# Re-timed prologue steps, last pipelined row block peeled out of the scalar and vector loops, and a staggered final epilogue

A Trainium2 kernel in raw Bass, reviewed for correctness before it was run.

## The reference

~~~python
import numpy as np
import jax
import jax.numpy as jnp
def _softmax(x, axis=-1):
    return jax.nn.softmax(x, axis=axis)
def _gelu(x):
    return jax.nn.gelu(x, approximate=True)
def _silu(x):
    return jax.nn.silu(x)
def _sigmoid(x):
    return jax.nn.sigmoid(x)
def _layernorm(x, axis=-1, eps=1e-05):
    m = jnp.mean(x, axis=axis, keepdims=True)
    v = jnp.var(x, axis=axis, keepdims=True)
    return (x - m) / jnp.sqrt(v + eps)
def _scatter_add(tgt, idx, src, axis=0):
    return tgt.at[idx].add(src)
def _segment_sum(src, seg, n):
    return jax.ops.segment_sum(src, seg, n)
kernel_name = 'mk_adj_resnorm_d1_adj_r2_368dfd'
def setup_inputs(seed: int=0):
    np.random.seed(seed)
    _w = jnp.asarray
    def _rec_inputs():
        import jax
        import jax.numpy as jnp
        _gk = jax.random.key(seed)
        x = -0.0005963 + 1.001 * jax.random.normal(jax.random.fold_in(_gk, 1), (2048, 256), jnp.float32)
        _a = jax.random.bernoulli(jax.random.fold_in(_gk, 2), 0.0078125, (2048, 2048))
        _a = jnp.logical_or(_a, jnp.swapaxes(_a, -1, -2))
        _a = jnp.logical_or(_a, jnp.eye(2048, dtype=bool))
        _af = _a.astype(jnp.float32)
        adj = _af
        return (x, adj)
    x, adj = _rec_inputs()
    def _L0_gnn_setup():
        import jax, jax.numpy as jnp
        import numpy as np
        N = 3072
        D_IN = 256
        D_OUT = 256
        DENSITY = 0.005
        key = jax.random.key(seed)
        ks = jax.random.split(key, 12)
        x = jax.random.normal(ks[0], (N, D_IN), dtype=jnp.float32)
        adj_a = (jax.random.uniform(ks[1], (N, N)) < DENSITY).astype(jnp.float32)
        adj_b = (jax.random.uniform(ks[2], (N, N)) < DENSITY).astype(jnp.float32)
        W_sa = jax.random.normal(ks[3], (D_IN, D_OUT), dtype=jnp.float32) * (1.414 / np.sqrt(D_IN + D_OUT))
        a_sa = jax.random.normal(ks[4], (1, 2 * D_OUT), dtype=jnp.float32) * (1.414 / np.sqrt(1 + 2 * D_OUT))
        stdv = 1.0 / np.sqrt(D_OUT)
        W_gcnb = jax.random.uniform(ks[5], (D_IN, D_OUT), minval=-stdv, maxval=stdv, dtype=jnp.float32)
        b_gcnb = jax.random.uniform(ks[6], (D_OUT,), minval=-stdv, maxval=stdv, dtype=jnp.float32)
        s = 1.0 / np.sqrt(2 * D_IN)
        Wa = jax.random.uniform(ks[7], (1, 2 * D_IN), minval=-s, maxval=s, dtype=jnp.float32)
        ba = jax.random.uniform(ks[8], (1,), minval=-s, maxval=s, dtype=jnp.float32)
        Wb = jax.random.uniform(ks[9], (1, 2 * D_IN), minval=-s, maxval=s, dtype=jnp.float32)
        bb = jax.random.uniform(ks[10], (1,), minval=-s, maxval=s, dtype=jnp.float32)
        return {'x': x, 'adj_a': adj_a, 'adj_b': adj_b, 'W_sa': W_sa, 'a_sa': a_sa, 'W_gcnb': W_gcnb, 'b_gcnb': b_gcnb, 'Wa': Wa, 'ba': ba, 'Wb': Wb, 'bb': bb}
    _L0_gnn_all = _L0_gnn_setup()
    _L0_gnn_in = {k: v for k, v in _L0_gnn_all.items() if k in ('W_sa', 'a_sa', 'W_gcnb', 'b_gcnb', 'Wa', 'ba', 'Wb', 'bb')}
    del _L0_gnn_all
    return {'x': x, 'adj': adj, 'L0_gnn_W_sa': _L0_gnn_in['W_sa'], 'L0_gnn_a_sa': _L0_gnn_in['a_sa'], 'L0_gnn_W_gcnb': _L0_gnn_in['W_gcnb'], 'L0_gnn_b_gcnb': _L0_gnn_in['b_gcnb'], 'L0_gnn_Wa': _L0_gnn_in['Wa'], 'L0_gnn_ba': _L0_gnn_in['ba'], 'L0_gnn_Wb': _L0_gnn_in['Wb'], 'L0_gnn_bb': _L0_gnn_in['bb']}
def reference(x, adj, L0_gnn_W_sa, L0_gnn_a_sa, L0_gnn_W_gcnb, L0_gnn_b_gcnb, L0_gnn_Wa, L0_gnn_ba, L0_gnn_Wb, L0_gnn_bb):
    import jax
    import jax.numpy as jnp
    def _L0_gnn_ref(x, adj_a, adj_b, W_sa, a_sa, W_gcnb, b_gcnb, Wa, ba, Wb, bb):
        import jax, jax.numpy as jnp
        import numpy as np
        N = 3072
        D_IN = 256
        D_OUT = 256
        DENSITY = 0.005
        type_sum_a = adj_a @ x
        type_sum_b = adj_b @ x
        attn_a = jax.nn.sigmoid(jnp.concatenate([type_sum_a, x], axis=1) @ Wa.T + ba)
        attn_b = jax.nn.sigmoid(jnp.concatenate([type_sum_b, x], axis=1) @ Wb.T + bb)
        h = x @ W_sa
        Hd = h.shape[1]
        s_left = h @ a_sa[0, :Hd]
        s_right = h @ a_sa[0, Hd:]
        scores = s_left[:, None] + s_right[None, :]
        e = jnp.where(adj_a != 0, jnp.exp(-jax.nn.leaky_relu(scores, 0.01)), 0.0)
        attn = e / (jnp.sum(e, axis=1, keepdims=True) + 1e-05)
        x_a = attn @ h
        x_b = adj_b @ (x @ W_gcnb) + b_gcnb
        return jax.nn.sigmoid(attn_a * x_a + attn_b * x_b)
    x = _layernorm(x + _L0_gnn_ref(x, adj, adj, L0_gnn_W_sa, L0_gnn_a_sa, L0_gnn_W_gcnb, L0_gnn_b_gcnb, L0_gnn_Wa, L0_gnn_ba, L0_gnn_Wb, L0_gnn_bb), axis=-1)
    return x
_drawn_inputs = setup_inputs
def setup_inputs(seed=0):
    import zlib
    import numpy as np
    out = dict(_drawn_inputs(seed))
    spreads = {}
    factors = {'L0_gnn_a_sa': 5.401, 'L0_gnn_b_gcnb': 8.0, 'L0_gnn_Wa': 4.394}
    for name, (base, spread) in spreads.items():
        noise = np.random.default_rng([zlib.crc32(name.encode()), seed]).standard_normal(out[name].shape)
        drawn = base * np.exp(spread * noise) if base else spread * noise
        out[name] = jnp.asarray(drawn.astype(out[name].dtype))
    for name, factor in factors.items():
        out[name] = (out[name] * factor).astype(out[name].dtype)
    return out
~~~

## The kernel before

This version passed the check below.

~~~python
from contextlib import ExitStack
import math
import concourse.bass as bass
from concourse import mybir
F32 = mybir.dt.float32
F16 = mybir.dt.float16
BF16 = mybir.dt.bfloat16
ALU = mybir.AluOpType
ACT = mybir.ActivationFunctionType
AX = mybir.AxisListType
MAXABS = bass.bass_isa.ReduceOp.absmax
MAX = bass.bass_isa.ReduceOp.max
P = 128
N = 2048
D = 256
KT = D // P
JT = N // P
IB = 512
NB = N // IB
IT = IB // P
GJ = 4
NG = JT // GJ
RC = 2 * D + 4
HC = D + 1
G0 = D + 2
GC = D + 2
ST = 8
SF = 8
LEAK = 0.01
EPS_SUM = 1e-5
EPS_VAR = 1e-5
S6_AFTER = 3
RELU_AT = (6, 9)
CAST_AT = (7, 10)
LOW_AT = (8, 11)
PRE = len(RELU_AT)
TAIL = 6
FSHIFT = 14 * math.log(2.0)
XTOP = 2.0 ** 14
RDOWN = 2.0 ** -21
BIG = 1e30
TINY = 1e-30
UNSCALE = 1.0 / (XTOP * XTOP * RDOWN)
def graph_layer(nc, xT, xrows, adjT, w_rhs, w_small, w_saT, a_cols, b_row, gate_bias, expo, out):
    with ExitStack() as ctx:
        def sb(name, shape, dt):
            return ctx.enter_context(nc.sbuf_tensor(name, shape, dt))
        def psum(name):
            return ctx.enter_context(nc.psum_tensor(name, [P, 512], F32))
        def sem(name):
            return ctx.enter_context(nc.semaphore(name))
        x_t = sb("x_t", [P, KT, N], F32)
        x_parts = sb("x_parts", [P, 2, KT * N], F16)
        x_hi, x_lo = x_parts[:, 0, :], x_parts[:, 1, :]
        w_f = sb("w_f", [P, KT, 2 * D], F32)
        w_hi = sb("w_hi", [P, KT, 2 * D], F16)
        w_lo = sb("w_lo", [P, KT, 2 * D], F16)
        w6 = sb("w6", [P, KT, 6], F32)
        wsat = sb("wsat", [P, KT, D], F32)
        acols = sb("acols", [P, KT, 2], F32)
        ones = sb("ones", [P, P], F32)
        vl_wide = sb("vl_wide", [P, KT, P], F32)
        peaks_x = sb("peaks_x", [P, NB], F32)
        peak_x = sb("peak_x", [P, 1], F32)
        peaks_w = sb("peaks_w", [P, 2], F32)
        peak_w = sb("peak_w", [P, 2], F32)
        top_x = sb("top_x", [P, 1], F32)
        top_w = sb("top_w", [P, 2], F32)
        inv_x = sb("inv_x", [P, 1], F32)
        inv_w = sb("inv_w", [P, 2], F32)
        scale_x = sb("scale_x", [P, 1], F32)
        scale_w = sb("scale_w", [P, 2], F32)
        w6_hi = sb("w6_hi", [P, KT, 6], F16)
        w6_lo = sb("w6_lo", [P, KT, 6], F16)
        unscale6 = sb("unscale6", [P, 1], F32)
        unscale = sb("unscale", [P, 1], F32)
        rscale = sb("rscale", [P, 1], F32)
        s6 = sb("s6", [P, JT, 6], F32)
        nsr = sb("nsr", [P, JT], F32)
        nsr_top = sb("nsr_top", [P, 1], F32)
        shift = sb("shift", [P, 1], F32)
        expo_f = sb("expo_f", [P, JT], F32)
        expo_q = sb("expo_q", [P, 1], F32)
        q = sb("q", [P, JT], F32)
        q_un = sb("q_un", [P, JT], F32)
        zc = sb("zc", [P, JT, 2], F32)
        zbias = sb("zbias", [P, 2], F32)
        bg = sb("bg", [P, D], F32)
        halfpow = sb("halfpow", [P, IT], F32)
        u_f = sb("u_f", [P, JT, 2], F32)
        sl_wide = sb("sl_wide", [P, N], F32)
        adj = sb("adj", [P, NB * JT * IB], F16)
        miss = sb("miss", [P, 2, GJ * IB], BF16)
        f_32 = sb("f_32", [P, SF, IB], F32)
        f_hi = sb("f_hi", [P, ST, IB], F16)
        f_lo = sb("f_lo", [P, ST, IB], F16)
        r_hi = sb("r_hi", [P, JT, RC], F16)
        r_lo = sb("r_lo", [P, JT, RC], F16)
        x_r = sb("x_r", [P, JT, D], F32)
        mix_a, mix_b, mix_c, th = (x_t[:, k, h * IT * D:(h + 1) * IT * D].rearrange("p (t d) -> p t d", t=IT)
                                   for k in range(KT) for h in range(2))
        late = x_parts[:].rearrange("p a b -> p (a b)").bitcast(F32)
        res = late[:, 0:IT * D].rearrange("p (t d) -> p t d", t=IT)
        att_s = late[:, IT * D:IT * (D + GC)].rearrange("p (t d) -> p t d", t=IT)
        gcn_s = late[:, IT * (D + GC):IT * (D + 2 * GC)].rearrange("p (t d) -> p t d", t=IT)
        z = sb("z", [P, IT, 2], F32)
        th_z = sb("th_z", [P, IT, 2], F32)
        gate = sb("gate", [P, IT, 2], F32)
        den = sb("den", [P, IT], F32)
        rden = sb("rden", [P, IT], F32)
        alpha = sb("alpha", [P, IT], F32)
        alpha2 = sb("alpha2", [P, IT], F32)
        beta = sb("beta", [P, IT], F32)
        stats = sb("stats", [P, IT, 6], F32)
        mean2 = sb("mean2", [P, IT], F32)
        spread = sb("spread", [P, IT], F32)
        diff = sb("diff", [P, IT], F32)
        diff2 = sb("diff2", [P, IT], F32)
        mean = sb("mean", [P, IT], F32)
        var_in = sb("var_in", [P, IT], F32)
        mv = sb("mv", [P, IT, 2], F32)
        var_eps = sb("var_eps", [P, IT], F32)
        rstd = sb("rstd", [P, IT], F32)
        nmr = sb("nmr", [P, IT], F32)
        att = [psum(f"att{i}") for i in range(IT)]
        gcn = [psum(f"gcn{i}") for i in range(IT)]
        v_loaded = sem("v_loaded")
        w_loaded = sem("w_loaded")
        misc_loaded = sem("misc_loaded")
        x_loaded = [sem(f"x_loaded{c}") for c in range(NB)]
        peak_parts = sem("peak_parts")
        rows_loaded = sem("rows_loaded")
        adj_dma = [sem(f"adj_dma{i}") for i in range(4)]
        adj_ready = sem("adj_ready")
        ones_set = sem("ones_set")
        v_done = sem("v_done")
        v_copied = sem("v_copied")
        vl_set = sem("vl_set")
        s6_done = sem("s6_done")
        s6_copied = sem("s6_copied")
        sl_done = sem("sl_done")
        sl_copied = sem("sl_copied")
        peak_w_done = sem("peak_w_done")
        peak_x_done = sem("peak_x_done")
        top_w_done = sem("top_w_done")
        top_x_done = sem("top_x_done")
        dve_step = sem("dve_step")
        scale_w_set = sem("scale_w_set")
        scale_x_set = sem("scale_x_set")
        w6_split = sem("w6_split")
        nsr_top_done = sem("nsr_top_done")
        shift_done = sem("shift_done")
        expo_set = sem("expo_set")
        q_done = sem("q_done")
        wh_done = sem("wh_done")
        w_split = sem("w_split")
        xh_done = sem("xh_done")
        xl_done = sem("xl_done")
        r_done = sem("r_done")
        rh_done = sem("rh_done")
        rl_done = sem("rl_done")
        r_cols = sem("r_cols")
        miss_set = sem("miss_set")
        relu_done = sem("relu_done")
        f32_done = sem("f32_done")
        fh_done = sem("fh_done")
        fl_done = sem("fl_done")
        sums_done = sem("sums_done")
        unit_used = sem("unit_used")
        att_out = sem("att_out")
        gcn_out = sem("gcn_out")
        z_set = sem("z_set")
        thz_done = sem("thz_done")
        gate_set = sem("gate_set")
        mixa_done = sem("mixa_done")
        mixc_done = sem("mixc_done")
        th_done = sem("th_done")
        var_set = sem("var_set")
        rstd_done = sem("rstd_done")
        norm_set = sem("norm_set")
        half_added = sem("half_added")
        mixb_done = sem("mixb_done")
        res_done = sem("res_done")
        stats_done = sem("stats_done")
        res_out = sem("res_out")
        stored = sem("stored")
        block = ctx.enter_context(nc.Block())
        x_hi3 = x_hi.rearrange("p (k i) -> p k i", k=KT)
        x_lo3 = x_lo.rearrange("p (k i) -> p k i", k=KT)
        r_banks = [*att, *gcn[2:]]
        def r_bank(t):
            return r_banks[t % len(r_banks)][:].rearrange("p (h d) -> p h d", h=2)
        def halves(r, t):
            return r[:, t, 0:2 * G0].rearrange("p (h d) -> p h d", h=2)[:, :, 0:D]
        def wait_sums(eng, b, it):
            if it == IT - 1 and not isinstance(b, int):
                eng.wait_ge(unit_used, b * JT + JT)
            else:
                eng.wait_ge(sums_done, b * (IT - 1) + it + 1)
        @block.sync
        def _(sp):
            for c in range(NB):
                sp.dma_start(x_t[:, :, c * IB:(c + 1) * IB], xT[:, :, c * IB:(c + 1) * IB]).then_inc(x_loaded[c], 16)
                if c == 0:
                    sp.dma_start(wsat[:], w_saT).then_inc(v_loaded, 16)
                    sp.dma_start(acols[:], a_cols).then_inc(v_loaded, 16)
                    sp.dma_start(w6[:, :, 0:4], w_small).then_inc(v_loaded, 16)
                    sp.dma_start(w_f[:], w_rhs).then_inc(w_loaded, 16)
            sp.dma_start(zbias[:], gate_bias.partition_broadcast(P)).then_inc(misc_loaded, 16)
            sp.dma_start(bg[:], b_row.partition_broadcast(P)).then_inc(misc_loaded, 16)
            sp.dma_start(halfpow[:], expo.partition_broadcast(P)).then_inc(misc_loaded, 16)
            sp.wait_ge(adj_ready, NG)
            sp.dma_start(x_r[:], xrows).then_inc(rows_loaded, 16)
            with sp.Fori(0, NB - 1) as b:
                sp.wait_ge(res_out, b * IT + IT)
                sp.dma_start(out[:, bass.ds(b * IT, IT), :],
                             x_r[:, bass.ds(b * IT, IT), :]).then_inc(stored, 16)
            for m in range(JT - IT, JT):
                sp.wait_ge(res_out, m + 1)
                sp.dma_start(out[:, m, :], x_r[:, m, :]).then_inc(stored, 16)
            sp.wait_ge(stored, (NB - 1 + IT) * 16)
        @block.gpsimd
        def _(pool):
            def load_adj(n):
                pool.dma_start(adj[:, n * GJ * IB:(n + 1) * GJ * IB],
                               adjT[:, n * GJ * IB:(n + 1) * GJ * IB]).then_inc(adj_dma[n % 4], 16)
            def landed(n):
                pool.wait_ge(adj_dma[n % 4], 16 * (n // 4 + 1))
                pool.sem_inc(adj_ready, 1)
            pool.wait_ge(peak_w_done, 1)
            nc.gpsimd.partition_all_reduce(top_w[:], peak_w[:], P, MAXABS).then_inc(top_w_done, 1)
            pool.wait_ge(x_loaded[NB - 1], 16)
            load_adj(0)
            pool.wait_ge(peak_x_done, 1)
            nc.gpsimd.partition_all_reduce(top_x[:], peak_x[:], P, MAXABS).then_inc(top_x_done, 1)
            load_adj(1)
            landed(0)
            pool.wait_ge(nsr_top_done, 1)
            nc.gpsimd.partition_all_reduce(shift[:], nsr_top[:], P, MAX).then_inc(shift_done, 1)
            load_adj(2)
            load_adj(3)
            for n in range(4, NB * NG):
                load_adj(n)
                landed(n - 3)
            for n in range(NB * NG - 3, NB * NG):
                landed(n)
            pool.wait_ge(misc_loaded, 16 * 3)
            with pool.Fori(0, NB - 1) as b:
                pool.wait_ge(var_set, b + 1)
                nc.gpsimd.tensor_tensor(rstd[:], var_eps[:], halfpow[:], ALU.pow).then_inc(rstd_done, 1)
            for it in range(IT):
                pool.wait_ge(var_set, NB + it)
                nc.gpsimd.tensor_tensor(rstd[:, it:it + 1], var_eps[:, it:it + 1], halfpow[:, it:it + 1],
                                        ALU.pow).then_inc(rstd_done, 1)
        @block.scalar
        def _(act):
            def exp_f(p, h, jt):
                act.wait_ge(relu_done, 2 * p + h + 1)
                nc.scalar.activation(f_32[:, jt % SF, :], f_32[:, jt % SF, :], ACT.Exp,
                                     bias=expo_f[:, jt:jt + 1], scale=-(1.0 - LEAK)).then_inc(f32_done, 1)
            def cast_f(p, jt):
                act.wait_ge(f32_done, 2 * p + 2)
                if not isinstance(p, int) or 2 * p >= ST:
                    act.wait_ge(unit_used, 2 * p - ST + 2)
                nc.scalar.copy(f_hi[:, jt % ST:jt % ST + 2, :], f_32[:, jt % SF:jt % SF + 2, :])\
                  .then_inc(fh_done, 1)
            def pair(p, jt):
                exp_f(p, 0, jt)
                exp_f(p, 1, jt + 1)
                if not isinstance(p, int) or p > PRE:
                    cast_f(p - 1, (jt - 2) % JT)
            def sl_copy(c):
                act.wait_ge(sl_done, c + 1)
                nc.scalar.copy(sl_wide[:, c * IB:(c + 1) * IB], att[c][:]).then_inc(sl_copied, 1)
            def x_high(c):
                nc.scalar.activation(x_hi3[:, :, c * IB:(c + 1) * IB], x_t[:, :, c * IB:(c + 1) * IB], ACT.Copy,
                                     scale=scale_x[:]).then_inc(xh_done, 1)
            act.wait_ge(v_done, 1)
            nc.scalar.copy(w6[:, :, 4:6], gcn[0][:, 0:2 * KT].rearrange("p (k c) -> p k c", k=KT))\
              .then_inc(v_copied, 1)
            act.wait_ge(scale_w_set, 1)
            for k in range(KT):
                nc.scalar.activation(w_hi[:, k, :], w_f[:, k, :], ACT.Copy,
                                     scale=scale_w[:, 0:1]).then_inc(wh_done, 1)
            sl_copy(0)
            sl_copy(1)
            act.wait_ge(scale_x_set, 1)
            x_high(0)
            x_high(1)
            sl_copy(2)
            sl_copy(3)
            x_high(2)
            x_high(3)
            for t in range(JT):
                act.wait_ge(r_done, t + 1)
                nc.scalar.activation(halves(r_hi, t), r_bank(t), ACT.Copy, scale=RDOWN).then_inc(rh_done, 1)
                if t == S6_AFTER + 2:
                    act.wait_ge(expo_set, 1)
                    nc.scalar.activation(q[:], s6[:, :, 4], ACT.Exp, bias=expo_q[:], scale=-LEAK).then_inc(q_done, 1)
                if t in RELU_AT:
                    exp_f(RELU_AT.index(t), 0, 2 * RELU_AT.index(t))
                    exp_f(RELU_AT.index(t), 1, 2 * RELU_AT.index(t) + 1)
                if t in CAST_AT:
                    cast_f(CAST_AT.index(t), 2 * CAST_AT.index(t))
            for p in range(PRE, JT // 2):
                pair(p, 2 * p)
                if p < IT + PRE:
                    g = p - PRE
                    act.wait_ge(rows_loaded, 16)
                    nc.scalar.activation(x_r[:, g * IT:(g + 1) * IT, :], x_r[:, g * IT:(g + 1) * IT, :],
                                         ACT.Copy, bias=0.5).then_inc(half_added, 1)
            def sums_copy(b):
                for it in range(IT):
                    wait_sums(act, b, it)
                    nc.scalar.copy(gcn_s[:, it, :], gcn[it][:, 0:GC]).then_inc(gcn_out, 1)
                    nc.scalar.copy(att_s[:, it, 0:HC], att[it][:, 0:HC]).then_inc(att_out, 1)
            def normalise(b):
                act.wait_ge(norm_set, b + 1)
                for it in range(IT):
                    nc.scalar.activation(x_r[:, bass.ds(b * IT + it, 1), :], res[:, it, :], ACT.Identity,
                                         scale=rstd[:, it:it + 1], bias=nmr[:, it:it + 1]).then_inc(res_out, 1)
            def tanh_gates(b):
                act.wait_ge(z_set, b + 1)
                nc.scalar.activation(th_z[:], z[:], ACT.Tanh, scale=0.5).then_inc(thz_done, 1)
            def gated_bias(it, gates):
                act.wait_ge(gate_set, gates)
                nc.scalar.activation(mix_a[:, it, :], bg[:], ACT.Copy,
                                     scale=gate[:, it, 1:2]).then_inc(mixa_done, 1)
            def tanh_mix(b, it):
                act.wait_ge(mixc_done, b * IT + it + 1)
                nc.scalar.activation(th[:, it, :], mix_c[:, it, :], ACT.Tanh, scale=0.5).then_inc(th_done, 1)
            act.wait_ge(misc_loaded, 16 * 3)
            with act.Fori(1, NB) as b:
                for h in range(JT // 2):
                    pair(b * (JT // 2) + h, 2 * h)
                    if h == 2:
                        sums_copy(b - 1)
                    if h == 3:
                        tanh_gates(b - 1)
                        gated_bias(0, b)
                        gated_bias(1, b)
                    if h == 4:
                        gated_bias(2, b)
                        gated_bias(3, b)
                        tanh_mix(b - 1, 0)
                    if h == 5:
                        tanh_mix(b - 1, 1)
                        tanh_mix(b - 1, 2)
                    if h == 6:
                        tanh_mix(b - 1, 3)
                    if h == 7:
                        normalise(b - 1)
            cast_f(NB * JT // 2 - 1, JT - 2)
            for it in range(IT):
                act.wait_ge(z_set, NB + it)
                nc.scalar.activation(th_z[:, it, :], z[:, it, :], ACT.Tanh, scale=0.5).then_inc(thz_done, 1)
                gated_bias(it, NB + it)
                tanh_mix(NB - 1, it)
        @block.vector
        def _(dve):
            chain = [0]
            def link(ins):
                chain[0] += 1
                ins.then_inc(dve_step, 1)
                dve.wait_ge(dve_step, chain[0])
            def missing(b, g):
                dve.wait_ge(adj_ready, b * NG + g + 1)
                nc.vector.tensor_scalar(miss[:, g % 2, :], adj[:, bass.ds((b * NG + g) * GJ * IB, GJ * IB)],
                                        0.0, BIG, ALU.is_equal, ALU.mult).then_inc(miss_set, 1)
            def masked_relu(n, b, jt):
                dve.wait_ge(miss_set, b * NG + jt // GJ + 1)
                nc.vector.scalar_tensor_tensor(
                    out=f_32[:, jt % SF, :], in0=sl_wide[:, bass.ds(b * IB, IB)], scalar=s6[:, jt, 5:6],
                    in1=miss[:, (jt // GJ) % 2, (jt % GJ) * IB:(jt % GJ + 1) * IB],
                    op0=ALU.add, op1=ALU.max).then_inc(relu_done, 1)
            def low_part(p, jt):
                dve.wait_ge(fh_done, p + 1)
                if not isinstance(p, int) or 2 * p >= ST:
                    dve.wait_ge(unit_used, 2 * p - ST + 2)
                nc.vector.tensor_tensor(f_lo[:, jt % ST:jt % ST + 2, :], f_32[:, jt % SF:jt % SF + 2, :],
                                        f_hi[:, jt % ST:jt % ST + 2, :], ALU.subtract).then_inc(fl_done, 1)
            def relus(p, b, jt):
                if jt % GJ == 0:
                    missing(b, jt // GJ)
                masked_relu(2 * p, b, jt)
                masked_relu(2 * p + 1, b, jt + 1)
            def pair(p, b, jt):
                relus(p, b, jt)
                if not isinstance(p, int) or p >= PRE + 2:
                    low_part(p - 2, (jt - 4) % JT)
            def x_low(c):
                dve.wait_ge(xh_done, c + 1)
                nc.vector.scalar_tensor_tensor(
                    out=x_lo3[:, :, c * IB:(c + 1) * IB], in0=x_t[:, :, c * IB:(c + 1) * IB],
                    scalar=scale_x[:], in1=x_hi3[:, :, c * IB:(c + 1) * IB],
                    op0=ALU.mult, op1=ALU.subtract).then_inc(xl_done, 1)
            nc.vector.memset(ones[:], 1.0).then_inc(ones_set, 1)
            nc.vector.memset(r_hi[:, :, D:D + 2], 1.0).then_inc(r_cols, 1)
            dve.wait_ge(ones_set, 1)
            def peak_of_x(c):
                dve.wait_ge(x_loaded[c], 16)
                nc.vector.tensor_reduce(peaks_x[:, c:c + 1], x_t[:, :, c * IB:(c + 1) * IB], AX.XY, ALU.max,
                                        apply_absolute_value=True).then_inc(peak_parts, 1)
            peak_of_x(0)
            dve.wait_ge(v_copied, 1)
            for k in range(KT):
                nc.vector.tensor_scalar(vl_wide[:, k, :], ones[:], w6[:, k, 4:5], None,
                                        ALU.mult).then_inc(vl_set, 1)
            nc.vector.tensor_reduce(peaks_w[:, 1:2], w6[:], AX.XY, ALU.max, apply_absolute_value=True)
            dve.wait_ge(w_loaded, 16)
            link(nc.vector.tensor_reduce(peaks_w[:, 0:1], w_f[:], AX.XY, ALU.max, apply_absolute_value=True))
            nc.vector.tensor_tensor(peak_w[:, 0:1], peaks_w[:, 0:1], peaks_w[:, 1:2], ALU.max)
            nc.vector.tensor_scalar(peak_w[:, 1:2], peaks_w[:, 1:2], TINY, None, ALU.max).then_inc(peak_w_done, 1)
            peak_of_x(1)
            dve.wait_ge(top_w_done, 1)
            link(nc.vector.tensor_scalar(top_w[:, 0:1], top_w[:, 0:1], TINY, None, ALU.max))
            link(nc.vector.reciprocal(inv_w[:], top_w[:]))
            nc.vector.tensor_scalar(scale_w[:], inv_w[:], XTOP, None, ALU.mult).then_inc(scale_w_set, 1)
            peak_of_x(2)
            peak_of_x(3)
            dve.wait_ge(peak_parts, NB)
            link(nc.vector.tensor_reduce(peaks_x[:, 0:1], peaks_x[:], AX.X, ALU.max))
            nc.vector.tensor_scalar(peak_x[:], peaks_x[:, 0:1], TINY, None, ALU.max).then_inc(peak_x_done, 1)
            for k in range(KT):
                dve.wait_ge(wh_done, k + 1)
                nc.vector.scalar_tensor_tensor(out=w_lo[:, k, :], in0=w_f[:, k, :], scalar=scale_w[:, 0:1],
                                               in1=w_hi[:, k, :], op0=ALU.mult,
                                               op1=ALU.subtract).then_inc(w_split, 1)
            dve.wait_ge(scale_w_set, 1)
            link(nc.vector.tensor_scalar(w6_hi[:], w6[:], scale_w[:, 1:2], None, ALU.mult))
            nc.vector.scalar_tensor_tensor(out=w6_lo[:], in0=w6[:], scalar=scale_w[:, 1:2], in1=w6_hi[:],
                                           op0=ALU.mult, op1=ALU.subtract).then_inc(w6_split, 1)
            dve.wait_ge(top_x_done, 1)
            link(nc.vector.reciprocal(inv_x[:], top_x[:]))
            nc.vector.tensor_scalar(scale_x[:], inv_x[:], XTOP, None, ALU.mult).then_inc(scale_x_set, 1)
            nc.vector.tensor_scalar(unscale[:], top_x[:], top_w[:, 0:1], UNSCALE, ALU.mult, ALU.mult)
            nc.vector.tensor_scalar(unscale6[:], top_x[:], top_w[:, 1:2], 1.0 / (XTOP * XTOP), ALU.mult, ALU.mult)
            dve.wait_ge(scale_x_set, 1)
            link(nc.vector.tensor_scalar(rscale[:], scale_x[:], scale_w[:, 0:1], RDOWN, ALU.mult, ALU.mult))
            for c in range(NB):
                x_low(c)
            def small_columns():
                dve.wait_ge(s6_done, 1)
                nc.vector.tensor_scalar(s6[:], gcn[1][:, 0:JT * 6].rearrange("p (t c) -> p t c", t=JT),
                                        unscale6[:], None, ALU.mult).then_inc(s6_copied, 1)
                dve.wait_ge(s6_copied, 1)
                link(nc.vector.tensor_scalar(nsr[:], s6[:, :, 5], -LEAK, None, ALU.mult))
                nc.vector.tensor_reduce(nsr_top[:], nsr[:], AX.X, ALU.max).then_inc(nsr_top_done, 1)
                link(nc.vector.tensor_scalar(u_f[:], s6[:, :, 0:2], rscale[:], None, ALU.mult))
                link(nc.vector.tensor_copy(r_hi[:, :, G0 + D:G0 + D + 2], u_f[:]))
                nc.vector.tensor_tensor(r_lo[:, :, G0 + D:G0 + D + 2], u_f[:], r_hi[:, :, G0 + D:G0 + D + 2],
                                        ALU.subtract).then_inc(r_cols, 1)
                dve.wait_ge(misc_loaded, 16 * 3)
                for c in range(2):
                    nc.vector.tensor_scalar(zc[:, :, c], s6[:, :, 2 + c], zbias[:, c:c + 1], None, ALU.add)
            def exponents():
                dve.wait_ge(shift_done, 1)
                nc.vector.tensor_scalar(expo_q[:], shift[:], -FSHIFT, None, ALU.add)
                nc.vector.tensor_scalar(expo_f[:], nsr[:], shift[:], FSHIFT, ALU.subtract, ALU.add)\
                  .then_inc(expo_set, 1)
            dve.wait_ge(sl_copied, 1)
            for t in range(JT):
                dve.wait_ge(rh_done, t + 1)
                nc.vector.scalar_tensor_tensor(
                    out=halves(r_lo, t), in0=r_bank(t), scalar=RDOWN,
                    in1=halves(r_hi, t), op0=ALU.mult, op1=ALU.subtract).then_inc(rl_done, 1)
                if t == S6_AFTER:
                    small_columns()
                if t == S6_AFTER + 1:
                    exponents()
                if t in RELU_AT:
                    relus(RELU_AT.index(t), 0, 2 * RELU_AT.index(t))
                if t in LOW_AT:
                    low_part(LOW_AT.index(t), 2 * LOW_AT.index(t))
            dve.wait_ge(q_done, 1)
            nc.vector.tensor_scalar(q_un[:], q[:], unscale[:], None, ALU.mult)
            for p in range(PRE, JT // 2):
                pair(p, 0, 2 * p)
            base = chain[0]
            LINKS = 7
            def block_link(b, k, ins):
                ins.then_inc(dve_step, 1)
                dve.wait_ge(dve_step, base + b * LINKS + k + 1)
            def gates_in(b):
                dve.wait_ge(gcn_out, (b + 1) * IT + IT)
                nc.vector.scalar_tensor_tensor(out=z[:], in0=gcn_s[:, :, D:D + 2], scalar=unscale[:],
                                               in1=zc[:, bass.ds(b * IT, IT), :], op0=ALU.mult,
                                               op1=ALU.add).then_inc(z_set, 1)
                dve.wait_ge(att_out, (b + 1) * IT + IT)
                block_link(b, 0, nc.vector.tensor_tensor(den[:], att_s[:, :, D], q[:, bass.ds(b * IT, IT)],
                                                         ALU.mult))
                block_link(b, 1, nc.vector.tensor_scalar(den[:], den[:], EPS_SUM, None, ALU.add))
                block_link(b, 2, nc.vector.reciprocal(rden[:], den[:]))
                block_link(b, 3, nc.vector.tensor_tensor(alpha[:], rden[:], q_un[:, bass.ds(b * IT, IT)],
                                                         ALU.mult))
            def gates_out(b):
                dve.wait_ge(thz_done, b + 1)
                nc.vector.tensor_scalar(gate[:], th_z[:], 0.5, 0.5, ALU.mult, ALU.add).then_inc(gate_set, 1)
                dve.wait_ge(gate_set, b + 1)
                nc.vector.tensor_scalar(beta[:], gate[:, :, 1], unscale[:], None, ALU.mult)
                block_link(b, 4, nc.vector.tensor_tensor(alpha2[:], alpha[:], gate[:, :, 0], ALU.mult))
            def mix(b, it, gcn_in, att_in):
                dve.wait_ge(mixa_done, b * IT + it + 1)
                nc.vector.scalar_tensor_tensor(out=mix_b[:, it, :], in0=gcn_in, scalar=beta[:, it:it + 1],
                                               in1=mix_a[:, it, :], op0=ALU.mult,
                                               op1=ALU.add).then_inc(mixb_done, 1)
                dve.wait_ge(mixb_done, b * IT + it + 1)
                nc.vector.scalar_tensor_tensor(out=mix_c[:, it, :], in0=att_in, scalar=alpha2[:, it:it + 1],
                                               in1=mix_b[:, it, :], op0=ALU.mult,
                                               op1=ALU.add).then_inc(mixc_done, 1)
            def residual(b, it):
                dve.wait_ge(th_done, b * IT + it + 1)
                nc.vector.scalar_tensor_tensor(out=res[:, it, :], in0=th[:, it, :], scalar=0.5,
                                               in1=x_r[:, bass.ds(b * IT + it, 1), :], op0=ALU.mult,
                                               op1=ALU.add).then_inc(res_done, 1)
                dve.wait_ge(res_done, b * IT + it + 1)
                nc.vector.bn_stats(stats[:, it, :], res[:, it, :]).then_inc(stats_done, 1)
            def variance(b):
                dve.wait_ge(stats_done, b * IT + IT)
                nc.vector.tensor_tensor(mean2[:], stats[:, :, 1], stats[:, :, 4], ALU.add)
                nc.vector.tensor_tensor(spread[:], stats[:, :, 2], stats[:, :, 5], ALU.add)
                block_link(b, 5, nc.vector.tensor_tensor(diff[:], stats[:, :, 1], stats[:, :, 4], ALU.subtract))
                nc.vector.tensor_scalar(mean[:], mean2[:], 0.5, None, ALU.mult)
                nc.vector.tensor_scalar(var_in[:], spread[:], 1.0 / D, EPS_VAR, ALU.mult, ALU.add)
                block_link(b, 6, nc.vector.tensor_tensor(diff2[:], diff[:], diff[:], ALU.mult))
                nc.vector.scalar_tensor_tensor(out=var_eps[:], in0=diff2[:], scalar=0.25, in1=var_in[:],
                                               op0=ALU.mult, op1=ALU.add).then_inc(var_set, 1)
            def norm_bias(b):
                dve.wait_ge(rstd_done, b + 1)
                nc.vector.scalar_tensor_tensor(out=nmr[:], in0=mean[:], scalar=-1.0, in1=rstd[:], op0=ALU.mult,
                                               op1=ALU.mult).then_inc(norm_set, 1)
            dve.wait_ge(half_added, IT)
            dve.wait_ge(sl_copied, NB)
            with dve.Fori(1, NB) as b:
                for h in range(JT // 2):
                    pair(b * (JT // 2) + h, b, 2 * h)
                    if h == 3:
                        gates_in(b - 1)
                        gates_out(b - 1)
                    for it in {4: (0,), 5: (1, 2), 6: (3,)}.get(h, ()):
                        mix(b - 1, it, gcn_s[:, it, 0:D], att_s[:, it, 0:D])
                    for it in {5: (0,), 6: (1, 2), 7: (3,)}.get(h, ()):
                        residual(b - 1, it)
                    if h == 7:
                        variance(b - 1)
                        norm_bias(b - 1)
            low_part(NB * JT // 2 - 2, JT - 4)
            low_part(NB * JT // 2 - 1, JT - 2)
            chain[0] = base + (NB - 1) * LINKS
            def gates_of(it):
                m, one = (NB - 1) * IT + it, slice(it, it + 1)
                wait_sums(dve, NB - 1, it)
                nc.vector.scalar_tensor_tensor(out=z[:, it, :], in0=gcn[it][:, D:D + 2], scalar=unscale[:],
                                               in1=zc[:, m, :], op0=ALU.mult, op1=ALU.add).then_inc(z_set, 1)
                link(nc.vector.tensor_scalar(den[:, one], att[it][:, D:D + 1], q[:, m:m + 1], EPS_SUM, ALU.mult,
                                             ALU.add))
                link(nc.vector.reciprocal(rden[:, one], den[:, one]))
                dve.wait_ge(thz_done, NB + it)
                nc.vector.tensor_scalar(gate[:, it, :], th_z[:, it, :], 0.5, 0.5, ALU.mult,
                                        ALU.add).then_inc(gate_set, 1)
                dve.wait_ge(gate_set, NB + it)
                nc.vector.tensor_scalar(beta[:, one], gate[:, it, 1:2], unscale[:], None, ALU.mult)
                link(nc.vector.tensor_scalar(alpha2[:, one], rden[:, one], q_un[:, m:m + 1], gate[:, it, 0:1],
                                             ALU.mult, ALU.mult))
            def finish(it):
                m, one = (NB - 1) * IT + it, slice(it, it + 1)
                residual(NB - 1, it)
                dve.wait_ge(stats_done, m + 1)
                link(nc.vector.bn_aggr(mv[:, it, :], stats[:, it, :]))
                nc.vector.tensor_scalar(var_eps[:, one], mv[:, it, 1:2], EPS_VAR, None,
                                        ALU.add).then_inc(var_set, 1)
                dve.wait_ge(rstd_done, NB + it)
                nc.vector.tensor_scalar(x_r[:, m, :], res[:, it, :], mv[:, it, 0:1], rstd[:, one], ALU.subtract,
                                        ALU.mult).then_inc(res_out, 1)
            for it in range(IT):
                gates_of(it)
                mix(NB - 1, it, gcn[it][:, 0:D], att[it][:, 0:D])
                finish(it)
        @block.tensor
        def _(pe):
            pe.wait_ge(v_loaded, 16 * 3)
            for k in range(KT):
                for dk in range(KT):
                    ins = nc.tensor.matmul(gcn[0][:, 2 * k:2 * k + 2], wsat[:, dk, k * P:(k + 1) * P],
                                           acols[:, dk, :], start=(dk == 0), stop=(dk == KT - 1))
            ins.then_inc(v_done, 1)
            pe.wait_ge(vl_set, KT)
            for c in range(NB):
                pe.wait_ge(x_loaded[c], 16)
                for k in range(KT):
                    ins = nc.tensor.matmul(att[c][:], vl_wide[:, k, :], x_t[:, k, c * IB:(c + 1) * IB],
                                           start=(k == 0), stop=(k == KT - 1))
                ins.then_inc(sl_done, 1)
            def x_products(out_ap, t, w_high, w_lowp):
                for k in range(KT):
                    xs = slice(k * N + t * P, k * N + (t + 1) * P)
                    for i, (xx, ww) in enumerate(((x_hi, w_high), (x_hi, w_lowp), (x_lo, w_high))):
                        ins = nc.tensor.matmul(out_ap, xx[:, xs], ww[:, k, :],
                                               start=(k == 0 and i == 0), stop=(k == KT - 1 and i == 2))
                return ins
            pe.wait_ge(w_split, KT)
            for t in range(JT):
                if t >= len(r_banks):
                    pe.wait_ge(rl_done, t - len(r_banks) + 1)
                elif t < NB:
                    pe.wait_ge(sl_copied, t + 1)
                pe.wait_ge(xl_done, t // IT + 1)
                x_products(r_banks[t % len(r_banks)][:], t, w_hi, w_lo).then_inc(r_done, 1)
                if t == S6_AFTER:
                    pe.wait_ge(w6_split, 1)
                    pe.wait_ge(xl_done, NB)
                    for m in range(JT):
                        ins = x_products(gcn[1][:, 6 * m:6 * m + 6], m, w6_hi, w6_lo)
                    ins.then_inc(s6_done, 1)
            pe.wait_ge(r_cols, 2)
            pe.wait_ge(s6_copied, 1)
            pe.sem_inc(gcn_out, IT)
            pe.sem_inc(att_out, IT)
            last = NB - 1
            def adj_part(b, jt, it):
                a = adj[:, bass.ds((b * JT + jt) * IB + it * P, P)]
                if jt == 0:
                    pe.wait_ge(gcn_out, b * IT + it + 1)
                nc.tensor.matmul(gcn[it][:, 0:GC], a, r_hi[:, jt, G0:RC], start=(jt == 0), stop=False,
                                 skip_group_check=True)
                nc.tensor.matmul(gcn[it][:, 0:GC], a, r_lo[:, jt, G0:RC], start=False, stop=(jt == JT - 1),
                                 skip_group_check=True)
            def high_part(b, jt, it):
                f = f_hi[:, jt % ST, it * P:(it + 1) * P]
                if jt == 0:
                    pe.wait_ge(rl_done, JT - IT + it + 1)
                    pe.wait_ge(att_out, b * IT + it + 1)
                nc.tensor.matmul(att[it][:, 0:HC], f, r_hi[:, jt, 0:HC], start=(jt == 0), stop=False,
                                 skip_group_check=True)
                nc.tensor.matmul(att[it][:, 0:D], f, r_lo[:, jt, 0:D], start=False, stop=False,
                                 skip_group_check=True)
            def low_part(b, jt, it):
                ins = nc.tensor.matmul(att[it][:, 0:HC], f_lo[:, jt % ST, it * P:(it + 1) * P],
                                       r_hi[:, jt, 0:HC], start=False, stop=(jt == JT - 1),
                                       skip_group_check=True)
                if jt == JT - 1 and (it < IT - 1 or b is last):
                    ins.then_inc(sums_done, 1)
                return ins
            def unit(b, jt):
                pe.wait_ge(rl_done, max(jt + 1, JT - IT))
                if jt % GJ == 0:
                    pe.wait_ge(adj_ready, b * NG + jt // GJ + 1)
                if jt in (0, JT - 1):
                    for it in range(IT):
                        adj_part(b, jt, it)
                        if it == 0:
                            pe.wait_ge(fh_done, b * (JT // 2) + jt // 2 + 1)
                            pe.wait_ge(fl_done, b * (JT // 2) + jt // 2 + 1)
                        high_part(b, jt, it)
                        ins = low_part(b, jt, it)
                else:
                    for it in range(IT):
                        adj_part(b, jt, it)
                    pe.wait_ge(fh_done, b * (JT // 2) + jt // 2 + 1)
                    for it in range(IT):
                        high_part(b, jt, it)
                    pe.wait_ge(fl_done, b * (JT // 2) + jt // 2 + 1)
                    for it in range(IT):
                        ins = low_part(b, jt, it)
                return ins
            with pe.Fori(0, NB - 1) as b:
                for jt in range(JT):
                    unit(b, jt).then_inc(unit_used, 1)
            for jt in range(JT - TAIL):
                unit(last, jt).then_inc(unit_used, 1)
            pe.wait_ge(adj_ready, NB * NG)
            for it in range(IT):
                for jt in range(JT - TAIL, JT):
                    adj_part(last, jt, it)
                    if it == 0:
                        pe.wait_ge(fh_done, (last * JT + jt) // 2 + 1)
                    high_part(last, jt, it)
                    if it == 0:
                        pe.wait_ge(fl_done, (last * JT + jt) // 2 + 1)
                    low_part(last, jt, it)
def kernel(x, adj, L0_gnn_W_sa, L0_gnn_a_sa, L0_gnn_W_gcnb, L0_gnn_b_gcnb, L0_gnn_Wa, L0_gnn_ba, L0_gnn_Wb,
           L0_gnn_bb):
    import numpy as np
    import concourse.bacc as bacc
    from concourse.bass_utils import run_bass_kernel_spmd
    x, adj = np.asarray(x), np.asarray(adj)
    w_sa, w_g = np.asarray(L0_gnn_W_sa), np.asarray(L0_gnn_W_gcnb)
    a_sa, wa, wb = np.asarray(L0_gnn_a_sa)[0], np.asarray(L0_gnn_Wa)[0], np.asarray(L0_gnn_Wb)[0]
    def rows(m):
        return np.ascontiguousarray(m.reshape(-1, P, m.shape[-1]).transpose(1, 0, 2))
    arrays = {
        "in_xT": rows(np.ascontiguousarray(x.T)),
        "in_xrows": rows(x),
        "in_adjT": np.ascontiguousarray(
            adj.T.reshape(JT, P, NB, IB).transpose(1, 2, 0, 3).reshape(P, NB * JT * IB)),
        "in_w": rows(np.concatenate([w_sa, w_g], axis=1)),
        "in_w_small": rows(np.stack([wa[:D], wb[:D], wa[D:], wb[D:]], axis=1)),
        "in_w_saT": rows(np.ascontiguousarray(w_sa.T)),
        "in_a_cols": rows(np.stack([a_sa[:D], a_sa[D:]], axis=1)),
        "in_b_row": np.ascontiguousarray(np.asarray(L0_gnn_b_gcnb)),
        "in_gate_bias": np.concatenate([np.asarray(L0_gnn_ba), np.asarray(L0_gnn_bb)]),
        "in_exponent": np.full((IT,), -0.5, np.float32),
    }
    nc = bacc.Bacc("TRN2", target_bir_lowering=False, num_devices=1)
    args = [nc.dram_tensor(name, a.shape, mybir.dt.from_np(a.dtype), kind="ExternalInput").ap()
            for name, a in arrays.items()]
    out = nc.dram_tensor("out_dram", (P, JT, D), F32, kind="ExternalOutput").ap()
    graph_layer(nc, *args, out)
    r = run_bass_kernel_spmd(nc, [arrays], core_ids=[0])
    got = r.results[0]["out_dram"]
    return np.ascontiguousarray(got.transpose(1, 0, 2).reshape(N, D))
~~~

## The change

The change spreads the first ReLU, exponential, cast and low-part steps further apart inside the r loop, so that scalar and vector wait less on each other. In the steady loop the previous block's gates, mixes and residuals are grouped one stage per step, and its normalisation moves behind the whole block. Block 3 is peeled out of both `Fori` loops through a shared `block_steps`, so that normalising block 2 can follow the last casts and low parts. The final epilogue is software-pipelined: tile `it`'s gates are started before tile `it - 1` is finished.

~~~diff
--- before.py
+++ after.py
@@ -29,11 +29,12 @@
 LEAK = 0.01
 EPS_SUM = 1e-5
 EPS_VAR = 1e-5
 S6_AFTER = 3
-RELU_AT = (6, 9)
-CAST_AT = (7, 10)
-LOW_AT = (8, 11)
+RELU_AT = (5, 8)
+EXP_AT = (7, 10)
+CAST_AT = (8, 11)
+LOW_AT = (10, 13)
 PRE = len(RELU_AT)
 TAIL = 6
 FSHIFT = 14 * math.log(2.0)
 XTOP = 2.0 ** 14
@@ -296,11 +297,11 @@
                 nc.scalar.activation(halves(r_hi, t), r_bank(t), ACT.Copy, scale=RDOWN).then_inc(rh_done, 1)
                 if t == S6_AFTER + 2:
                     act.wait_ge(expo_set, 1)
                     nc.scalar.activation(q[:], s6[:, :, 4], ACT.Exp, bias=expo_q[:], scale=-LEAK).then_inc(q_done, 1)
-                if t in RELU_AT:
-                    exp_f(RELU_AT.index(t), 0, 2 * RELU_AT.index(t))
-                    exp_f(RELU_AT.index(t), 1, 2 * RELU_AT.index(t) + 1)
+                if t in EXP_AT:
+                    exp_f(EXP_AT.index(t), 0, 2 * EXP_AT.index(t))
+                    exp_f(EXP_AT.index(t), 1, 2 * EXP_AT.index(t) + 1)
                 if t in CAST_AT:
                     cast_f(CAST_AT.index(t), 2 * CAST_AT.index(t))
             for p in range(PRE, JT // 2):
                 pair(p, 2 * p)
@@ -329,29 +330,27 @@
             def tanh_mix(b, it):
                 act.wait_ge(mixc_done, b * IT + it + 1)
                 nc.scalar.activation(th[:, it, :], mix_c[:, it, :], ACT.Tanh, scale=0.5).then_inc(th_done, 1)
             act.wait_ge(misc_loaded, 16 * 3)
-            with act.Fori(1, NB) as b:
+            def block_steps(b):
                 for h in range(JT // 2):
                     pair(b * (JT // 2) + h, 2 * h)
                     if h == 2:
                         sums_copy(b - 1)
                     if h == 3:
                         tanh_gates(b - 1)
-                        gated_bias(0, b)
-                        gated_bias(1, b)
                     if h == 4:
-                        gated_bias(2, b)
-                        gated_bias(3, b)
-                        tanh_mix(b - 1, 0)
+                        for it in range(IT):
+                            gated_bias(it, b)
                     if h == 5:
-                        tanh_mix(b - 1, 1)
-                        tanh_mix(b - 1, 2)
-                    if h == 6:
-                        tanh_mix(b - 1, 3)
-                    if h == 7:
-                        normalise(b - 1)
+                        for it in range(IT):
+                            tanh_mix(b - 1, it)
+            with act.Fori(1, NB - 1) as b:
+                block_steps(b)
+                normalise(b - 1)
+            block_steps(NB - 1)
             cast_f(NB * JT // 2 - 1, JT - 2)
+            normalise(NB - 2)
             for it in range(IT):
                 act.wait_ge(z_set, NB + it)
                 nc.scalar.activation(th_z[:, it, :], z[:, it, :], ACT.Tanh, scale=0.5).then_inc(thz_done, 1)
                 gated_bias(it, NB + it)
@@ -530,23 +529,29 @@
                 nc.vector.scalar_tensor_tensor(out=nmr[:], in0=mean[:], scalar=-1.0, in1=rstd[:], op0=ALU.mult,
                                                op1=ALU.mult).then_inc(norm_set, 1)
             dve.wait_ge(half_added, IT)
             dve.wait_ge(sl_copied, NB)
-            with dve.Fori(1, NB) as b:
+            def block_steps(b):
                 for h in range(JT // 2):
                     pair(b * (JT // 2) + h, b, 2 * h)
                     if h == 3:
                         gates_in(b - 1)
+                    if h == 4:
                         gates_out(b - 1)
-                    for it in {4: (0,), 5: (1, 2), 6: (3,)}.get(h, ()):
-                        mix(b - 1, it, gcn_s[:, it, 0:D], att_s[:, it, 0:D])
-                    for it in {5: (0,), 6: (1, 2), 7: (3,)}.get(h, ()):
-                        residual(b - 1, it)
-                    if h == 7:
+                    if h == 5:
+                        for it in range(IT):
+                            mix(b - 1, it, gcn_s[:, it, 0:D], att_s[:, it, 0:D])
+                    if h == 6:
+                        for it in range(IT):
+                            residual(b - 1, it)
                         variance(b - 1)
-                        norm_bias(b - 1)
+            with dve.Fori(1, NB - 1) as b:
+                block_steps(b)
+                norm_bias(b - 1)
+            block_steps(NB - 1)
             low_part(NB * JT // 2 - 2, JT - 4)
             low_part(NB * JT // 2 - 1, JT - 2)
+            norm_bias(NB - 2)
             chain[0] = base + (NB - 1) * LINKS
             def gates_of(it):
                 m, one = (NB - 1) * IT + it, slice(it, it + 1)
                 wait_sums(dve, NB - 1, it)
@@ -561,22 +566,29 @@
                 dve.wait_ge(gate_set, NB + it)
                 nc.vector.tensor_scalar(beta[:, one], gate[:, it, 1:2], unscale[:], None, ALU.mult)
                 link(nc.vector.tensor_scalar(alpha2[:, one], rden[:, one], q_un[:, m:m + 1], gate[:, it, 0:1],
                                              ALU.mult, ALU.mult))
-            def finish(it):
-                m, one = (NB - 1) * IT + it, slice(it, it + 1)
+            def spread_of(it):
+                one = slice(it, it + 1)
                 residual(NB - 1, it)
-                dve.wait_ge(stats_done, m + 1)
+                dve.wait_ge(stats_done, (NB - 1) * IT + it + 1)
                 link(nc.vector.bn_aggr(mv[:, it, :], stats[:, it, :]))
                 nc.vector.tensor_scalar(var_eps[:, one], mv[:, it, 1:2], EPS_VAR, None,
                                         ALU.add).then_inc(var_set, 1)
+            def normalise(it):
+                m, one = (NB - 1) * IT + it, slice(it, it + 1)
                 dve.wait_ge(rstd_done, NB + it)
                 nc.vector.tensor_scalar(x_r[:, m, :], res[:, it, :], mv[:, it, 0:1], rstd[:, one], ALU.subtract,
                                         ALU.mult).then_inc(res_out, 1)
-            for it in range(IT):
-                gates_of(it)
-                mix(NB - 1, it, gcn[it][:, 0:D], att[it][:, 0:D])
-                finish(it)
+            for it in range(IT + 1):
+                if it < IT:
+                    gates_of(it)
+                if it >= 1:
+                    spread_of(it - 1)
+                if it < IT:
+                    mix(NB - 1, it, gcn[it][:, 0:D], att[it][:, 0:D])
+                if it >= 1:
+                    normalise(it - 1)
         @block.tensor
         def _(pe):
             pe.wait_ge(v_loaded, 16 * 3)
             for k in range(KT):
~~~

## The check

The check is the build for the chip, then a run in the instruction-level simulator with its race detector on. The run must end, and the outputs must be finite and agree with the reference within bounds. The ways it can end:

A. it passes
B. a data race: two accesses to the same memory (SBUF, PSUM or DRAM) that nothing orders, a PSUM bank conflict among them
C. a semaphore race: a wait that different increments can meet, or an increment or clear that is not ordered with a wait and can change what the wait sees
D. deadlock or hang: instructions wait on each other for ever, whether the build finds the cycle, the simulator stops, or the run times out
E. NaN or inf turns up in an output or on the way
F. wrong values: finite, but they differ from the reference by more than the check allows
G. a read of memory that was never written or still holds another tile's data, or an access out of bounds
H. the build refuses the kernel: no space, an operand or instruction that the hardware rules do not allow, or a check of the builder such as low-precision accumulation
I. the chip stops the program with an error

## The review, before the run

**Prologue re-timing.** Safe.
- The vector engine runs relus at t=5 and 8. `s6` is ready from t=3, and `adj_ready` 1 comes from `landed(0)`.
- The scalar engine runs exps at t=7 and 10. `expo_set` was waited at t=5, and `relu_done` 1–4 come from earlier steps.
- Casts at t=8 and 11 need `f32_done` 2 and 4. Low parts at t=10 and 13 need `fh_done` 1 and 2. Every wait points to an earlier t.
- `f_32` slots 0–3 are next written by relus 4 and 5, after `low_part(0)` and `low_part(1)` in vector order, and behind vector's wait for `miss_set` 3, whose increment comes from a vector instruction issued after both.

**Steady loop, b = 1, 2.** Safe.
- The order is `sums_copy` h=2, `gates_in` and tanh h=3, `gates_out` and `gated_bias` h=4, mix and `tanh_mix` h=5, residual and variance h=6. Each wait is met at the same or an earlier step.
- `normalise(b - 1)` now follows h=7. The next write of `res` waits on `th_done`, which the scalar engine raises only after that normalise, so `res`, `nmr` and `rstd` stay ordered.
- `LINKS = 7` still matches links 0–6 per block.

**Peeled block: least trust.** `block_steps(NB - 1)` runs with b as the Python integer 3. Helpers that test `isinstance(..., int)` now take another branch.
- In `pair`, `cast_f` and `low_part` the integer branch is correct: p ≥ 24 still passes `p > PRE` and `2 * p >= ST`. The largest `unit_used` wait is 56, and 58 increments exist.
- `sums_copy(b - 1)` calls `wait_sums(act, 2, it)`. Its test is `if it == IT - 1 and not isinstance(b, int)`. Previously b was a loop value, so tile 3 waited on `unit_used` ≥ 48. Now b is 2, so tile 3 takes the else branch: `sums_done` ≥ 2·3 + 3 + 1 = 10.

**Increments of `sums_done`.** The tensor engine raises it only under `if jt == JT - 1 and (it < IT - 1 or b is last)`. Blocks 0–2 give three each, 9 in all. Tile 3 of those blocks is signalled only through `unit_used`. The tenth increment is block 3, tile 0, at jt=15.

**Can the tenth arrive?** No.
- The scalar engine copies tiles 0–2 of block 2 (`sums_done` 7, 8, 9). Then `gcn_out` and `att_out` stand at 4 + 8 + 3 = 15. It stops at `sums_done` ≥ 10, in h=2 of the peeled block.
- The tensor engine enters `unit(last, 0)`. Tiles 0–2 run, since `fh_done` 25 and `fl_done` 25 are available. Tile 3 waits in `adj_part` for `gcn_out` ≥ 3·4 + 3 + 1 = 16. That needs the copy the scalar engine has not issued.
- The vector engine reaches h=3 and waits in `gates_in(2)` for `gcn_out` ≥ 16.
- Pool waits for `var_set` 3, and sync waits for `res_out` 12 with 8 done.

Scalar waits on the tensor engine's last block, and the tensor engine waits on scalar's tile 3 copy. Nothing else increments either semaphore, so the cycle is closed. Even without the `gcn_out` wait, jt=15 needs casts the scalar engine issues after h=2.

**Could something fail earlier?**
- `bass.ds` slices were already used with integers in block 0 and in the tail, so shapes and the build look fine.
- No new buffers, dtypes or PSUM banks appear. Each semaphore keeps its single incrementing engine, apart from old ones such as `gcn_out` that the previous version already used.
- The new tail (`spread_of`, vector `normalise`) is never reached. Its waits on `thz_done`, `stats_done` and `rstd_done` look consistent. Numerics are unchanged.

A fix would make the tile 3 branch depend on whether b is the last block, for example `b != NB - 1`, instead of on its Python type.

Chances: A 2%, B 2%, C 2%, D 91%, E 0.5%, F 1%, G 0.5%, H 1%, I 0%.
Forecast: D.

## The result

The version deadlocked.

~~~text
DeadlockException: Deadlock detected!
simulate(): machine quiescent with 19 timeline(s) still parked — deadlock:
  core 0 I-1124: parked on SemWait { wait: SyncWait { sync_type: semaphore, id: 150, ant_name: Some("gcn_out"), wait_mode: sem_ge_imm, wait_value: Some(16), wait_reg: None }, receive_overhead_ns: 7 }
  core 0 I-1126: parked on DeviceAcquire { device: Engine { engine: DVE, component: WAIT_STAGE }, role: OTHER, parts: DeviceParts { mask: 65535, mode: 0 } }
  core 0 I-1128: parked on DeviceAcquire { device: Engine { engine: DVE, component: WAIT_STAGE }, role: OTHER, parts: DeviceParts { mask: 65535, mode: 0 } }
  core 0 I-1130: parked on DeviceAcquire { device: Engine { engine: DVE, component: WAIT_STAGE }, role: OTHER, parts: DeviceParts { mask: 65535, mode: 0 } }
  core 0 I-1132: parked on DeviceAcquire { device: Engine { engine: DVE, component: WAIT_STAGE }, role: OTHER, parts: DeviceParts { mask: 65535, mode: 0 } }
  core 0 I-1134: parked on DeviceAcquire { device: Engine { engine: DVE, component: WAIT_STAGE }, role: OTHER, parts: DeviceParts { mask: 65535, mode: 0 } }
  core 0 I-159: parked on SemWait { wait: SyncWait { sync_type: semaphore, id: 157, ant_name: Some("var_set"), wait_mode: sem_ge_reg, wait_value: None, wait_reg: Some("Pool_tmp_156") }, receive_overhead_ns: 35 }
  core 0 I-160: parked on DeviceAcquire { device: Engine { engine: Pool, component: WAIT_STAGE }, role: OTHER, parts: DeviceParts { mask: 65535, mode: 0 } }
  core 0 I-2439: parked on DeviceAcquire { device: Engine { engine: PE, component: WAIT_STAGE }, role: OTHER, parts: DeviceParts { mask: 65535, mode: 0 } }
  core 0 I-2439: parked on SemWait { wait: SyncWait { sync_type: semaphore, id: 150, ant_name: Some("gcn_out"), wait_mode: sem_ge_imm, wait_value: Some(16), wait_reg: None }, receive_overhead_ns: 29 }
  core 0 I-2440: parked on DeviceAcquire { device: Engine { engine: PE, component: WAIT_STAGE }, role: OTHER, parts: DeviceParts { mask: 65535, mode: 0 } }
  core 0 I-2442: parked on DeviceAcquire { device: Engine { engine: PE, component: WAIT_STAGE }, role: OTHER, parts: DeviceParts { mask: 65535, mode: 0 } }
  core 0 I-2805: parked on SemWait { wait: SyncWait { sync_type: semaphore, id: 164, ant_name: Some("res_out"), wait_mode: sem_ge_reg, wait_value: None, wait_reg: Some("SP_tmp_72") }, receive_overhead_ns: 0 }
  core 0 I-545: parked on SemWait { wait: SyncWait { sync_type: semaphore, id: 147, ant_name: Some("sums_done"), wait_mode: sem_ge_imm, wait_value: Some(10), wait_reg: None }, receive_overhead_ns: 8 }
[cut]
~~~

## The repair

A later version passed the same check. Against the failing version:

~~~diff
--- before.py
+++ after.py
@@ -194,7 +194,7 @@
         def halves(r, t):
             return r[:, t, 0:2 * G0].rearrange("p (h d) -> p h d", h=2)[:, :, 0:D]
         def wait_sums(eng, b, it):
-            if it == IT - 1 and not isinstance(b, int):
+            if it == IT - 1 and not (isinstance(b, int) and b == NB - 1):
                 eng.wait_ge(unit_used, b * JT + JT)
             else:
                 eng.wait_ge(sums_done, b * (IT - 1) + it + 1)
~~~

## Why

**The fault.** `wait_sums` picks its semaphore by the Python type of `b`: `if it == IT - 1 and not isinstance(b, int):`. In the old loop `with act.Fori(1, NB) as b`, `b - 1` was a loop value, so tile 3 of blocks 0 to 2 waited on `unit_used`. The change peels block 3 with `block_steps(NB - 1)`. There `sums_copy(b - 1)` becomes `sums_copy(2)` with a plain integer. Tile 3 of block 2 falls into the else branch and waits for `sums_done` ≥ 2·3 + 3 + 1 = 10.

**The increments.** The tensor engine raises `sums_done` only under `if jt == JT - 1 and (it < IT - 1 or b is last)`. Blocks 0 to 2 give 3 each, 9 in all. The tenth comes from block 3, tile 0, `jt` = 15.

**Where each engine stands, in its code order.**
- Scalar: the wait for `sums_done` ≥ 10 stands before the copies of block 2, tile 3. The first of those copies would be the sixteenth increment of `gcn_out`. Until then `gcn_out` is 4 (`pe.sem_inc(gcn_out, IT)`) + 4 + 4 + 3 = 15.
- Tensor: `adj_part(last, 0, 3)` waits for `gcn_out` ≥ 3·4 + 3 + 1 = 16. It stands in `unit(last, 0)`, before the `jt` = 15 matmul that would raise `sums_done` to 10.
- Vector: `gates_in(2)` waits for `gcn_out` ≥ 3·4 + 4 = 16.

So scalar waits for the tensor engine and the tensor engine waits for scalar. Vector is held by scalar as well. Pool and sync are downstream: vector has done `variance` for blocks 0 and 1 only, and scalar has normalised only those two.

**The tool's message.** It shows two waits on `gcn_out` with value 16. I-2439 is also listed at PE's WAIT_STAGE. I-1124 fits `gates_in(2)`, the only `gcn_out` wait outside the tensor engine, and DVE instructions are queued after it. I-545 waits for `sums_done` 10. Vector's tail has a wait with the same value, for tile 0, but vector is parked before it. That leaves scalar. These waits are `sem_ge_imm`, as integer blocks would give, while the parked `var_set` and `res_out` waits inside loops are `sem_ge_reg`.

**The repair.** Its only changed line is the condition, now `not (isinstance(b, int) and b == NB - 1)`. For `b` = 2, tile 3 waits for `unit_used` ≥ 2·16 + 16 = 48. That increment rides on the matmul returned by `unit(2, 15)`, which is `low_part` of tile 3, the last matmul that tile needs.

Nothing scalar issues after that wait is needed to get there. `unit(2, 15)` asks for `fh_done` and `fl_done` 24. Scalar's `cast_f(23)` runs at h=0 of the peeled block, and vector's `low_part(23)` at h=1.

Vector's tail calls with `NB - 1` still use `sums_done` 10 to 13, and block 3 gives four increments. This cures the fault: the wait again names an event that implies the data is ready, and the ordering is not loosened.

**What has nothing to do with it.** The later version keeps the new `RELU_AT`, `EXP_AT`, `CAST_AT` and `LOW_AT`, the regrouped steps, the moved `normalise` and `norm_bias`, and the staggered tail, and it passed. With the branch put right, the peeled version passed this check.

**Not settled.** The list is cut, and the tool names no engine for I-545 or I-1124. Those two assignments rest on the code. The register-held values for Pool and sync are not printed.

## On a chip

It would hang on a chip too: the tenth increment of `sums_done` and the sixteenth of `gcn_out` each wait for the other in the engines' own program order, whatever the timing. This rests on the counts in the code; the Trainium skill's page "Debugging Trainium Hangs" names an unsatisfiable set of semaphore waits as one usual cause of a kernel hang. Not run on a chip.

## The review in hindsight

The review was right. The deciding step was asking what changes when `b` becomes "the Python integer 3", checking each helper that tests the type, and finding that `sums_copy(b - 1)` now takes the `sums_done` branch. It then counted producers against the wait, "9 in all" against 10, and followed the tenth back through `gcn_out` ≥ 16. The 10 and the 16 are values the tool printed; the 9 rests on the code.

It also did not stop at the missing increment. It placed the tenth increment in block 3 and showed that the tensor engine cannot get there, which separates a deadlock from a wait that is merely late.

One weak spot is the suggested fix, "for example `b != NB - 1`, instead of on its Python type". In the loops `b` is a loop value, and nothing shown says what comparing it with an integer does when the kernel is built. The repair keeps the `isinstance` test as a guard and adds the comparison only for integers. The bare form is not run.

## What to carry to other kernels

When a hardware loop's trip is peeled into plain Python, search every helper it reaches for tests on the loop variable's type, since they silently switch branch. Here `isinstance(b, int)` had come to mean "last block", and the peeled trip passed the block before it. For each wait that changes semaphore, count the increments produced before the waiter must move, and check that the next one does not lie behind the waiter's own later work.
